# A change to a kernel

A Trainium2 kernel in raw Bass. Each change is traced through the code before it is run; then its result is given, and at the end why.

## The inputs

From the reference program:

~~~python
kernel_name = 'mk_adj_ffn_d2_adj_r2_dc3b48'
~~~

The reference program's inputs, by name, type and shape:

~~~text
x: float32 [32, 256, 128]
adj: float32 [32, 256, 256]
L0_gnn_W_rel: float32 [128, 128]
L0_gnn_b_rel: float32 [128]
L0_gnn_W_root: float32 [128, 128]
L0_gnn_ln_gamma: float32 [128]
L0_gnn_ln_beta: float32 [128]
L0_ffn_Wr: float32 [128, 8]
L0_ffn_br: float32 [8]
L0_ffn_W1: float32 [8, 128, 256]
L0_ffn_b1: float32 [8, 256]
L0_ffn_W2: float32 [8, 256, 128]
L0_ffn_b2: float32 [8, 128]
L0_ffn_gamma: float32 [128]
L0_ffn_beta: float32 [128]
L1_gnn_W_t: float32 [128, 128]
L1_gnn_b_t: float32 [128]
L1_gnn_W_h: float32 [128, 128]
L1_gnn_theta: float32 [128, 128]
L1_ffn_router_w: float32 [8, 128]
L1_ffn_w1: float32 [8, 341, 128]
L1_ffn_w2: float32 [8, 128, 341]
L1_ffn_w3: float32 [8, 341, 128]
~~~

## The kernel

This version passes the check below. Parts that the changes do not touch are left out, as marked.

~~~python
import concourse.bass as bass
from concourse import mybir
from contextlib import ExitStack
P = 128
UNROLL = 4
PEEL = 12
LN_EPS = 1e-5
DEG_EPS = 1e-6
def pipeline(eng, count, lag, step, peel=PEEL, until=None, later=None, start=0):
    whole = count // UNROLL
    for n in range(start, peel):
        step(n, n % UNROLL)
    for first, end, do in ((peel, whole * UNROLL, step),) if until is None else ((peel, until, step), (until, whole * UNROLL, later)):
        with eng.Fori(first // UNROLL, end // UNROLL) as g:
            for u in range(UNROLL):
                do(g * UNROLL + u, u)
    for n in range(whole * UNROLL, count + lag):
        do(n, n % UNROLL)
def for_more(eng, first, end, step):
    with eng.Fori(first // UNROLL, end // UNROLL) as g:
        for u in range(UNROLL):
            step(g * UNROLL + u, u)
# ... lines 23 to 27 left out
def build(nc, x, adj, W_rel, b_rel, W_root, g_gamma, g_beta, Wr, br, W1, b1, W2, b2, f_gamma, f_beta,
# ... lines 29 to 32 left out
    AX = mybir.AxisListType
    B, S, D = x.shape
    T = S // P
    NT = B * T
    E, _, F = W1.shape
    FC = F // P
    K = 2
# ... lines 40 to 43 left out
    BLOCKS = 2
    NTB = NT // BLOCKS
    NGB = NTB * K + E
    NG = BLOCKS * NGB
# ... lines 48 to 51 left out
    with ctx:
# ... lines 53 to 56 left out
        def sem(name):
            return ctx.enter_context(nc.semaphore(name))
# ... lines 59 to 61 left out
        X = sb("X", [P, NT, D])
        HB = B // BLOCKS
# ... lines 64 to 69 left out
        hold = sb("hold", [1, 3])
# ... lines 71 to 81 left out
        ones = sb("ones", [P, P])
# ... lines 83 to 113 left out
        nbc = sb("nbc", [P, BLOCKS * NQ, 2, T])
        tri = sb("tri", [P, P])
        etab = sb("etab", [P, NG])
        etab_i = sb("etab_i", [1, NG + 8], mybir.dt.int32)
        etab_f = sb("etab_f", [1, NG + 8])
        gidx = sb("gidx", [P, NGB])
        tok_id = sb("tok_id", [P, NT])
        pad_row = sb("pad_row", [P, ROW])
        slots_dram = dram("slots_dram", (NG * P, ROW))
        y_dram = dram("y_dram", (K * NT * P, D))
        slot_i = sb("slot_i", [P, NT, K], mybir.dt.int32)
        scatter_i = sb("scatter_i", [P, NG], mybir.dt.int32)
        isk1 = sb("isk1", [P, 4, 1])
        gate = sb("gate", [P, NG])
        W1b = sb("W1b", [P, 4, K, F])
        W2b = sb("W2b", [P, 4, K, FC, D])
        gT = sb("gT", [P, 2, K, FC, S])
# ... lines 131 to 155 left out
        PS = pb("PS", [P, 8, 512])
        ps = [PS[:, i] for i in range(8)]
# ... lines 158 to 169 left out
        w13_raw += [w2flat[:, 2 * K * F:2 * K * F + W13]]
# ... lines 171 to 173 left out
        ajflat = AJ[:].rearrange("p a t s -> p (a t s)")
        dd, oo, mn, ee = [ajflat[:, i * 512:(i + 1) * 512].rearrange("p (a t c) -> p a t c", a=2, t=T) for i in range(4)]
        SR = NTB * E
# ... lines 177 to 182 stand in the diff
            def carve(*shape):
                n = 1
                for d in shape:
# ... lines 186 to 201 left out
        v_ = [in_xp(NTB) for _ in range(8)]
        cnt = [in_xp(E) for _ in range(6)]
# ... lines 204 to 206 left out
        z_y1, z_y2, z_sum = ya[:, 0, 0:2 * D], ybb[:, 0, 0:2 * D], ya[:, 1, 0:2 * D]
        def tokens(t, m):
            return t[:, bass.ds(m * T, T), :]
        def tile(t, m):
            return t[:, bass.ds(m, 1), :].rearrange("p o c -> p (o c)")
        s_id = sem("s_id"); s_ones = sem("s_ones"); s_row = sem("s_row"); s_wg = sem("s_wg"); s_colp = sem("s_colp"); s_col = sem("s_col"); s_cen = sem("s_cen"); s_mix = sem("s_mix"); s_wgp = sem("s_wgp"); s_wgm = sem("s_wgm")
        x_in = [sem(f"x_in{i}") for i in range(4)]
        adj_in = [sem(f"adj_in{i}") for i in range(4)]
        at_ps = sem("at_ps"); at_sb = sem("at_sb"); at_out = [sem(f"at_out{i}") for i in range(4)]
        stat = sem("stat"); pow0 = sem("pow0"); q_rdy = sem("q_rdy")
        ab_a = sem("ab_a"); nb1 = sem("nb1"); f_nb = sem("f_nb"); z_rdy = sem("z_rdy"); xx_rdy = sem("xx_rdy")
        z_ps = sem("z_ps"); hT_rdy = sem("hT_rdy"); hr_ps = sem("hr_ps"); hr_rdy = sem("hr_rdy")
        cv_ps = sem("cv_ps"); cv_read = sem("cv_read"); x1_rdy = sem("x1_rdy"); stat1 = sem("stat1"); q1_rdy = sem("q1_rdy"); pow1 = sem("pow1")
        xp_rdy = sem("xp_rdy"); xp_ps = sem("xp_ps"); xp_sb = sem("xp_sb")
        s_cst = sem("s_cst"); rlink = sem("rlink"); route0_ps = sem("route0_ps"); route0_in = sem("route0_in"); r_sub = sem("r_sub"); r_exp = sem("r_exp")
        r_b2 = sem("r_b2"); r_b2w = sem("r_b2w"); r_b2d = sem("r_b2d"); r_b2b = sem("r_b2b"); r_eidx = sem("r_eidx")
        w_in = [sem(f"w_in{i}") for i in range(4)]
        f_h = sem("f_h"); f_g = sem("f_g"); f_y = sem("f_y"); f_xn = sem("f_xn"); f_xb = sem("f_xb"); f_xbeta = sem("f_xbeta")
        f_sum = sem("f_sum"); f_st = sem("f_st"); f_q = sem("f_q"); f_pow = sem("f_pow"); f_n = sem("f_n"); f_gm = sem("f_gm"); x2_rdy = sem("x2_rdy")
        s_wc = sem("s_wc"); c_deg = sem("c_deg"); c_norm = sem("c_norm")
        ws_in = sem("ws_in")
        wp_ps = sem("wp_ps"); wp_sb = sem("wp_sb")
        at_in = [sem(f"at_in{i}") for i in range(4)]
        c_st = sem("c_st"); c_q = sem("c_q"); c_pow = sem("c_pow"); c_z = sem("c_z"); c_zt = sem("c_zt"); c_xT = sem("c_xT"); c_p = sem("c_p")
# ... lines 231 to 237 stand in the diff
        e_xt = sem("e_xt"); e_xT = sem("e_xT"); e_is = sem("e_is"); e_gate = sem("e_gate"); e_h = sem("e_h"); e_silu = sem("e_silu"); e_hh = sem("e_hh")
        e_ht = sem("e_ht"); e_hT = sem("e_hT"); e_y = sem("e_y"); e_ys = sem("e_ys"); e_sc = [sem(f"e_sc{i}") for i in range(4)]
        o_in = [sem(f"o_in{i}") for i in range(4)]; o_b = sem("o_b"); o_out = [sem(f"o_out{i}") for i in range(4)]
        z_in = sem("z_in"); z_b = sem("z_b"); z_out = sem("z_out")
# ... lines 242 to 251 left out
        LAG4 = M_LGC
        START2 = (0, 2 * HB + M_X3 - 1)
        START3 = (START2[0] + HB, START2[1] + HB)
# ... lines 255 to 260 stand in the diff
            return half * NQ + n - lag - half * HB
        def over_halves(ffn0, gnn1, t):
            for half in range(BLOCKS):
                n = t - START2[half] + half * HB
                if half * HB <= n < (half + 1) * HB + LAG3:
                    ffn0(n, half)
# ... lines 267 to 274 stand in the diff
            sp.dma_start(rows[0:1, :], g_gamma.rearrange("(a c) -> a c", a=1)).then_inc(s_row, 16)
            sp.dma_start(rows[1:2, :], g_beta.rearrange("(a c) -> a c", a=1)).then_inc(s_row, 16)
            sp.dma_start(rows[2:10, :], router_w).then_inc(s_row, 16)
            def load_raw(e):
                for i, w in enumerate((w1, w3)):
# ... lines 280 to 283 left out
            def load(n, u):
                if live(n, 0, B):
                    reused(sp, q_rdy, n, 4, per=3)
                    sp.dma_start(tokens(X, n), x[bass.ds(n, 1)].rearrange("o (p t) c -> p (o t) c", p=P)).then_inc(x_in[u], 16)
                m = n - L_ADJ
                if live(n, L_ADJ, B):
                    v = (u - L_ADJ) % 4
                    reused(sp, at_ps, m, 4)
                    sp.dma_start(AJ[:, v], adj[bass.ds(m, 1)].rearrange("o (p t) j -> p (o t) j", p=P)).then_inc(adj_in[v], 16)
                if isinstance(n, int) and n in range(4, 4 + 2 * E, 2):
                    load_raw(n // 2 - 2)
                m = n - L_STORE
                if live(n, L_STORE, B):
                    v = (u - L_STORE) % 4
                    sp.wait_ge(at_sb, m + 1)
                    sp.dma_start(adjT_dram[bass.ds(m, 1)].rearrange("o p f -> p (o f)"), AT[:, v].rearrange("p t i -> p (t i)")).then_inc(at_out[v], 16)
                if live(n, 0, B):
                    if isinstance(n, int) and n == 1:
                        sp.dma_start(Wr_sb[:], Wr).then_inc(s_cst, 16)
                        for i, w in enumerate((theta, W_h, W_t)):
# ... lines 304 to 310 left out
                    if isinstance(n, int) and n == 0:
# ... lines 312 to 314 left out
            pipeline(sp, B, L_STORE, load, peel=20)
            sp.wait_ge(r_eidx, 1)
            def load_b2(n):
                sp.dma_start(b2b[:, bass.ds(n, 4)].rearrange("p b c -> p (b c)"), b2w_dram[bass.ds(n, 4)].rearrange("b c -> (b c)").unsqueeze(0).to_broadcast([P, 4 * D])).then_inc(r_b2b, 16)
            def load_experts(n):
# ... lines 320 to 327 left out
                for k, e in enumerate((both % E, both // E)):
                    sp.dma_start(W1b[:, u, k], W1[bass.ds(e, 1)].rearrange("o d f -> d (o f)")).then_inc(w_in[u], 16)
                    sp.dma_start(W2b[:, u, k], W2[bass.ds(e, 1)].rearrange("o (c p) d -> p (o c) d", p=P)).then_inc(w_in[u], 16)
# ... lines 331 to 336 left out
            def load_pad(block, part):
                first = (block * NGB + part * (NGB // 4)) * P
                sp.dma_start(slots_dram[first:first + NGB // 4 * P].rearrange("(g p) c -> p g c", p=P),
                             pad_row[:].unsqueeze(1).to_broadcast([P, NGB // 4, ROW])).then_inc(d_pad[block], 16)
            sp.wait_ge(pad_out, 4)
            for half in range(BLOCKS):
                base = half * HB
                for n in range(base + 4 * half, base + HB):
# ... lines 345 to 352 left out
                for n in range(base + 4, base + HB):
                    load_adjT(n)
                    if half == 0 and n >= HB - 4:
                        load_experts(n + 4)
                if half == 0:
                    for n in range(HB, HB + 4):
                        load_adjT(n)
            sp.wait_ge(d_sc[0], 16 * K * NTB)
            def load_slots(n, u):
                reused(sp, e_gate, n, 4, per=2)
                reused(sp, e_xt, n, 4)
                sp.dma_start(XS[:, u], slots_dram[bass.ds(n * P, P)]).then_inc(e_in[u], 16)
            pipeline(sp, NGB, 0, load_slots, peel=4)
            sp.wait_ge(d_sc[1], 16 * K * NTB)
            for_more(sp, NGB, GIVEN, load_slots)
            for u in range(4):
                sp.wait_ge(e_sc[u], 16 * (NGB // 4))
# ... lines 370 to 386 stand in the diff
            sp.wait_ge(z_out, 16 * (NTB // 2))
            def load_y(n, u):
                if live(n, 0, NTB // 4):
                    if not isinstance(n, int) or n >= 4:
                        sp.wait_ge(o_out[u], (n - u) * 4)
                    sp.dma_start(ya[:, u].rearrange("p (b t c) -> p b t c", t=T, c=D), y_dram[bass.ds(n * 4 * P + NTB * P, 4 * P)].rearrange("(b p t) c -> p b t c", p=P, t=T)).then_inc(o_in[u], 16)
                    sp.dma_start(ybb[:, u].rearrange("p (b t c) -> p b t c", t=T, c=D), y_dram[bass.ds(n * 4 * P + (NTB + NT) * P, 4 * P)].rearrange("(b p t) c -> p b t c", p=P, t=T)).then_inc(o_in[u], 16)
            pipeline(sp, NTB // 4, 0, load_y, peel=4)
        @block.gpsimd
        def _(gp):
# ... lines 397 to 399 left out
            gp.memset(ones[:], 1.0).then_inc(s_ones, 1)
# ... lines 401 to 409 left out
            gp.iota(gidx[:], pattern=[[1, NGB]], base=0, channel_multiplier=0, allow_small_or_imprecise_dtypes=True).then_inc(pad_out, 1)
            gp.iota(tok_id[:].rearrange("p (b t) -> p b t", t=T), pattern=[[T * P, B], [1, T]], base=0, channel_multiplier=T, allow_small_or_imprecise_dtypes=True).then_inc(pad_out, 1)
            gp.affine_select(out=tri[:], in_=ones[:], compare_op=ALU.is_gt, fill=0.0, base=0,
# ... lines 413 to 417 left out
            def step(n, u):
                if live(n, 0, B):
# ... lines 420 to 423 left out
                    gp.tensor_tensor(ab[:, u, 0], q[:, u, 0], ones[:, 0:T], ALU.add)
                    gp.tensor_tensor(ab[:, u, 1], q[:, u, 0], nm[:, u], ALU.mult).then_inc(ab_a, 1)
                m = n - L_XX
                if live(n, L_XX, B):
# ... lines 428 to 430 left out
                    for t in range(T):
                        last = gp.tensor_scalar(xx[:, v, t], X[:, m * T + t], ab[:, v, 0, t:t + 1], ab[:, v, 1, t:t + 1], ALU.mult, ALU.add)
                    last.then_inc(xx_rdy, 1)
                m = n - L_X1
                if live(n, L_X1, B):
                    gp.wait_ge(q1_rdy, (m + 1) * 2)
                    gp.tensor_tensor(rstd1[:, bass.ds(m * T, T)], q1[:, (u - L_X1) % 2], minus_half[:, 0:T], ALU.pow).then_inc(pow1, 1)
                    gp.wait_ge(pow1, m + 1)
                    gp.tensor_tensor(bias1[:, bass.ds(m * T, T)], rstd1[:, bass.ds(m * T, T)], nm1[:, (u - L_X1) % 2], ALU.mult).then_inc(nb1, 1)
            for n in range(B + LAG1):
                step(n, n % UNROLL)
# ... lines 442 to 448 left out
            def ffn0(n, half):
# ... lines 450 to 455 left out
                if within(n, L_SUM, half):
                    v = m % 4
                    reused(gp, x2_rdy, m, 4)
                    gp.tensor_tensor(xbeta[:, v], tokens(X, m), fbet[:].unsqueeze(1).to_broadcast([P, T, D]), ALU.add).then_inc(f_xbeta, 1)
# ... lines 460 to 463 left out
            def dispatch(j, ks=range(K)):
                gp.wait_ge(q_done, 1 + j // NTB)
                for k in ks:
                    gp.indirect_dma_start(slots_dram, bass.IndirectOffsetOnAxis(ap=slot_i[:, j, k:k + 1].bitcast(mybir.dt.uint32), axis=0),
                                          rows_sb[:, j], None).then_inc(d_sc[j // NTB], 16)
            def gnn1(n, half):
                m = n - M_Z
                if within(n, M_Z, half) and half == 0:
# ... lines 472 to 474 left out
                    for t in range(T):
                        last = gp.tensor_scalar(z[:, m % 2, t], X[:, m * T + t], rstd[:, at, 0, t:t + 1], nbc[:, at, 0, t:t + 1], ALU.mult, ALU.add)
                    last.then_inc(c_z, 1)
                m = n - M_X3
                if within(n, M_X3, half) and half == 0:
                    gp.wait_ge(c_exp, m + 1)
                    gp.wait_ge(c_t2, m + 1)
                    gp.tensor_tensor(tokens(X, m), tokens(X, m), ee[:, m % 2], ALU.add).then_inc(x3_rdy, 1)
# ... lines 483 to 493 left out
            for t in range(TICKS):
                over_halves(ffn0, gnn1, t)
# ... lines 496 to 502 stand in the diff
                v = m % 4
                gp.wait_ge(e_ys, m + 1)
                if m >= 4:
                    gp.wait_ge(e_sc[v], m // 4 * 16)
# ... lines 507 to 514 stand in the diff
        @block.scalar
        def _(act):
            act.wait_ge(s_colp, 1)
# ... lines 518 to 525 left out
            def step(n, u):
                m = n - L_XPT
                if live(n, L_XPT, B):
                    act.wait_ge(xp_ps, m + 1)
                    act.activation(X0T[:, bass.ds(m * S, S)], ps_xp[:, 0:S], ACT.Identity, accum_out=tok_sum[:, bass.ds(m, 1)]).then_inc(xp_sb, 1)
                m = n - L_XP
                if live(n, L_XP, B):
# ... lines 533 to 535 left out
                    for t in range(T):
                        last = act.activation(xp[:, v % 2, t], tile(X, m * T + t), ACT.Identity, scale=rstd1[:, bass.ds(m * T + t, 1)], bias=bias1[:, bass.ds(m * T + t, 1)])
# ... lines 538 to 545 left out
                if live(n, L_AT, B):
# ... lines 547 to 549 left out
                    if not isinstance(m, int) or m >= 4:
# ... lines 551 to 558 left out
            def turned_out(e):
# ... lines 560 to 564 left out
                act.activation(w2T[0:HL, e, HC - 1], p2[0:HL, (HC - 1) * D:HC * D], ACT.Copy).then_inc(wp_sb, 1)
            pipeline(act, B, LAG1 - 2, step)
            for n in range(B + LAG1 - 2, B + LAG1):
                turned_out(n - (B + LAG1 - 2))
                step(n, n % UNROLL)
# ... lines 570 to 583 left out
            def ffn0(n, half):
# ... lines 585 to 591 left out
                if within(n, 0, half):
# ... lines 593 to 602 left out
                    for k in range(K):
                        act.wait_ge(f_h, n * K + k + 1)
                        for c in range(FC):
                            act.activation(gT[:, n % 2, k, c], ps[2 + n % 2 * K + k][:, c * S:(c + 1) * S], ACT.Gelu, bias=b1s[:, n, k, c:c + 1]).then_inc(f_g, 1)
            def route_exp(b):
                act.wait_ge(q_sub, b + 1)
                act.activation(R_of[b][1], R_of[b][0], ACT.Exp).then_inc(q_exp, 1)
# ... lines 610 to 658 left out
            def ffn1(n, u):
                m = n - N_MUL
                if live(n, N_MUL, NG):
                    v = (u - N_MUL) % 4
                    act.wait_ge(e_h, m + 1)
                    reused(act, e_hh, m, 2)
                    act.activation(sg[:, v % 2], ps[1 + v % 2][:, 0:H], ACT.Silu).then_inc(e_silu, 1)
                m = n - N_Y
                if live(n, N_Y, NG):
                    v = (u - N_Y) % 4
                    act.wait_ge(e_y, m + 1)
                    act.wait_ge(e_gate, (m + 1) * 2)
                    if not isinstance(m, int) or m >= RING:
                        act.wait_ge(e_sc[v], (m - v) * 4 + 16 - RING * 4)
                    act.activation(YS[:, m % RING] if isinstance(m, int) else YS[:, bass.ds(m % RING, 1)].rearrange("p o c -> p (o c)"), ps[6 + v % 2][:, 0:D], ACT.Copy, scale=gate[:, bass.ds(m, 1)]).then_inc(e_ys, 1)
                m = n - N_HT
                if live(n, N_HT, NG):
                    v = (u - N_HT) % 4
                    act.wait_ge(e_ht, m + 1)
                    reused(act, e_y, m, 2)
                    act.activation(hhT[:, v % 2].rearrange("p c s -> p (c s)"), ps[5][:, 0:HC * P], ACT.Copy).then_inc(e_hT, 1)
# ... lines 680 to 684 left out
            def store(n, u):
                act.wait_ge(o_b, n * 2 + 2)
                act.dma_start(out[bass.ds(n * 2 + B // BLOCKS, 2)].rearrange("b (p t) c -> p b t c", p=P), ya[:, u].rearrange("p (b t c) -> p b t c", t=T, c=D)).then_inc(o_out[u], 16)
            pipeline(act, NTB // 4, 0, store, peel=4)
            for u in range(4):
                act.wait_ge(o_out[u], 16 * (NTB // 16))
            act.wait_ge(z_out, 16 * (NTB // 2))
        @block.vector
        def _(dve):
# ... lines 694 to 701 left out
            def step(n, u):
# ... lines 703 to 706 left out
                if new:
                    held(x_in[u], (n - u) * 4 + 16)
                    for t in range(T):
                        dve.bn_stats(st[:, u % 2, t], tile(X, n * T + t)).then_inc(stat, 1)
                if old:
                    dve.wait_ge(xx_rdy, m + 1)
                    dve.wait_ge(cv_ps, m + 1)
                    dve.scalar_tensor_tensor(tokens(X, m), pc[:, :, 0:D], 0.0, xx[:, v], ALU.max, ALU.add).then_inc(x1_rdy, 1)
# ... lines 715 to 718 left out
                if old:
                    dve.wait_ge(x1_rdy, m + 1)
                    dve.tensor_scalar(deg[:, bass.ds(m * T, T)], pc[:, :, D:D + 1].rearrange("p t o -> p (t o)"), 1.0, None, ALU.mult).then_inc(cv_read, 1)
                    for t in range(T):
                        dve.bn_stats(st1[:, v % 2, t], tile(X, m * T + t)).then_inc(stat1, 1)
# ... lines 724 to 784 left out
            dve.tensor_copy(ohT[:], ps[3][0:E, 128:128 + K * B]).then_inc(route0_in, 1)
# ... lines 786 to 795 left out
            for c in range(FC):
                dve.tensor_copy(b1s[:, :, :, c:c + 1].rearrange("p b k o -> p k (b o)"), ps[7][:, 256 + c * K * B:256 + (c + 1) * K * B].rearrange("p (k b) -> p k b", k=K))
            dve.wait_ge(route0_ps, PS_DENSE)
            link(dve.tensor_copy(wk[:].rearrange("p b k -> p k b"), ps[3][:, 384:384 + K * B].rearrange("p (k b) -> p k b", k=K)))
            dve.tensor_copy(wd8[:], ps[3][0:E, 448:448 + B]).then_inc(route0_in, 1)
            dve.memset(hold[:], 0.0).then_inc(route0_in, 1)
            def ffn0(n, half):
# ... lines 803 to 805 left out
                py = ps[(1, 6)[m % 2]].rearrange("p (k t c) -> p k t c", k=K, t=T)
# ... lines 807 to 816 left out
                if old:
                    dve.wait_ge(f_gm, k + 1)
                    dve.wait_ge(f_xbeta, k + 1)
                    dve.tensor_tensor(tokens(X, k), yb[:, w], xbeta[:, w], ALU.add).then_inc(x2_rdy, 1)
# ... lines 821 to 831 left out
            def qlink_(ins):
                qlinks[0] += 1
                ins.then_inc(qlink, 1)
                dve.wait_ge(qlink, qlinks[0])
            def oe(v, n=NTB):
                return v.unsqueeze(2).to_broadcast([P, n, E])
            def ot(v, n=NTB):
                return v.unsqueeze(1).to_broadcast([P, n, E])
            def of_block(t, b):
                return t[:, b * NTB:(b + 1) * NTB]
            top = [v_[2], v_[3]]
            def route_logits(b):
                R = R_of[b]
                dve.wait_ge(c_lg, (b + 1) * HB)
                qlink_(dve.tensor_reduce(v_[0], lgt[b], AX.X, ALU.max))
# ... lines 847 to 915 stand in the diff
                qlink_(dve.tensor_scalar(etab_f[:, N_Y + b * NGB:N_Y + (b + 1) * NGB], etab_b[0:1], float(E), None, ALU.mult))
                now = etab_f[:, N_H + b * NGB:N_H + (b + 1) * NGB]
                qlink_(dve.tensor_tensor(now, now, etab_b[0:1], ALU.add))
                qlink_(dve.tensor_copy(etab_i[:, steps], etab_f[:, steps]))
                if b == 0:
                    qlink_(dve.memset(etab_i[:, 0:N_H], 0))
# ... lines 922 to 927 stand in the diff
                m = n - M_LGC
                if within(n, M_LGC, half):
                    at = m % HB * T
# ... lines 931 to 935 left out
                if within(n, M_X3, half) and half > 0:
                    dve.wait_ge(c_exp, j + 1)
                    dve.wait_ge(c_t2, j + 1)
                    dve.tensor_tensor(tokens(X, j), tokens(X, j), ee[:, j % 2], ALU.add).then_inc(x3_rdy, 1)
                if new:
                    dve.wait_ge(x2_rdy, n + 1)
                    for t in range(T):
                        dve.bn_stats(stc[:, at % 2, 0, t], X[:, n * T + t]).then_inc(c_st, 1)
# ... lines 944 to 953 left out
                if old:
                    held(x3_rdy, k + 1, 1)
                    for t in range(T):
                        dve.bn_stats(stc[:, at % 2, 1, t], X[:, k * T + t]).then_inc(c_st3, 1)
# ... lines 958 to 977 left out
                if mid:
# ... lines 979 to 981 left out
                    dve.scalar_tensor_tensor(tokens(X, m), oo[:, m % 2], 0.0, tokens(X, m), ALU.max, ALU.add).then_inc(c_t2, 1)
            for t in range(TICKS):
                over_halves(ffn0, gnn1, t)
                if t == ROUTING:
                    dve.wait_ge(pad_out, 6)
# ... lines 987 to 1012 stand in the diff
                    v = (u - N_MUL) % 4
                    dve.wait_ge(e_silu, m + 1)
                    reused(dve, e_ht, m, 2)
                    dve.tensor_tensor(hh[:, v % 2, 0:H], ps[3 + v % 2][:, 0:H], sg[:, v % 2], ALU.mult).then_inc(e_hh, 1)
                m = n - N_XT
                if live(n, N_XT, NG):
                    v = (u - N_XT) % 4
                    dve.wait_ge(e_xt, m + 1)
                    reused(dve, e_h, m, 2)
                    dve.tensor_copy(xsT[:, v % 2], ps[0][:, 0:P]).then_inc(e_xT, 1)
                    dve.tensor_scalar(isk1[:, v], XS[:, v, D + 2:D + 3], etab[:, bass.ds(m, 1)], None, ALU.is_equal).then_inc(e_is, 1)
                m = n - N_XT
                if live(n, N_XT, NG):
                    v = (u - N_XT) % 4
# ... lines 1027 to 1046 stand in the diff
                dve.wait_ge(o_in[u], (n - u) * 8 + 32)
                dve.tensor_tensor(ybb[:, u], ybb[:, u], ya[:, u], ALU.add).then_inc(o_b, 1)
                dve.wait_ge(o_b, n * 2 + 1)
                dve.tensor_tensor(ya[:, u], ybb[:, u], X[:, bass.ds(n * 4 + NTB, 4), :].rearrange("p t c -> p (t c)"), ALU.add).then_inc(o_b, 1)
            pipeline(dve, NTB // 4, 0, last_sum, peel=4)
        @block.tensor
        def _(pe):
# ... lines 1054 to 1107 left out
            def turn(e):
# ... lines 1109 to 1114 left out
                if e >= 2:
                    pe.wait_ge(wp_sb, e - 1)
# ... lines 1117 to 1124 left out
            pipeline(pe, B, LAG1 - 3, step)
            for n in range(B + LAG1 - 3, B + LAG1):
                turn(n - (B + LAG1 - 3)) if n < B + LAG1 - 1 else None
                step(n, n % UNROLL)
# ... lines 1129 to 1134 left out
            pe.matmul(ps[3][0:B, 0:E], ones[0:B, 0:B], rt[3][:], start=True, stop=True).then_inc(route0_ps, 1)
# ... lines 1136 to 1138 left out
            pe.matmul(ps[7][:, 64:64 + B], ones[0:B, :], each_e[:, 0], start=True, stop=False)
            pe.matmul(ps[7][:, 64:64 + B], times_E[:], each_e[:, 1], start=False, stop=True).then_inc(route0_ps, 1)
            for k in range(K):
# ... lines 1142 to 1145 left out
            for c in range(FC):
                last = pe.matmul(ps[7][:, 256 + c * K * B:256 + (c + 1) * K * B], b1_sb[:, c * P:(c + 1) * P], ohT[:], start=True, stop=True)
            last.then_inc(route0_ps, 1)
            pe.wait_ge(route0_in, IN_WEIGHT)
            pe.matmul(ps[3][:, 384:384 + K * B], ones[0:B, :], each_w[:].rearrange("p k b -> p (k b)"), start=True, stop=True)
# ... lines 1151 to 1155 left out
            pe.wait_ge(wp_sb, E)
# ... lines 1157 to 1164 left out
            def ffn0(n, half):
                if within(n, 0, half):
                    if n == HB:
                        pe.wait_ge(c_pr, HB)
                    pe.wait_ge(w_in[n % 4], n // 4 * 64 + 64)
                    reused(pe, f_g, n, 2, per=K * FC)
                    for k in range(K):
                        for c in range(FC):
                            last = pe.matmul(ps[2 + n % 2 * K + k][:, c * S:(c + 1) * S], W1b[:, n % 4, k, c * P:(c + 1) * P], X0T[:, n * S:(n + 1) * S], start=True, stop=True)
                        last.then_inc(f_h, 1)
                m = n - L_Y
                if within(n, L_Y, half):
                    if m == HB:
                        pe.wait_ge(c_o, HB * 3)
                    pe.wait_ge(f_g, (m + 1) * K * FC)
                    reused(pe, f_sum, m, 2, per=2)
                    for k in range(K):
                        for t in range(T):
                            at = (k * T + t) * D
                            for c in range(FC):
                                last = pe.matmul(ps[(1, 6)[m % 2]][:, at:at + D], gT[:, m % 2, k, c, t * P:(t + 1) * P], W2b[:, m % 4, k, c], start=(c == 0), stop=(c == FC - 1))
                    last.then_inc(f_y, 1)
# ... lines 1187 to 1194 stand in the diff
                    at = nth(n, M_ZT, half)
                    if at > 0:
                        pe.wait_ge(c_xT, at)
# ... lines 1198 to 1204 stand in the diff
                    if second:
                        m = n - M_Z3T
                        pe.wait_ge(c_z3, m + 1)
# ... lines 1208 to 1229 left out
                if within(n, M_P, half):
                    at = nth(n, M_P, half)
                    pp = PS[:, 2 + 2 * (m % 2):4 + 2 * (m % 2)]
                    if m % HB == 0:
                        pe.wait_ge(c_wc, 1)
                        pe.wait_ge(f_sum, (m + HB) * 2)
# ... lines 1236 to 1238 left out
                        last = pe.matmul(pp[:, t, 0:3 * D], turned[:, at % 2, t * P:(t + 1) * P], Wc[:].rearrange("p a c -> p (a c)"), start=True, stop=True)
                    last.then_inc(c_p, 1)
            for t in range(TICKS):
# ... lines 1242 to 1250 stand in the diff
                e_of_h, e_of_y = both % E, both // E
                m = n - N_Y
                if live(n, N_Y, NG):
                    v = (u - N_Y) % 4
                    pe.wait_ge(e_hT, m + 1)
                    reused(pe, e_ys, m, 2)
                    for c in range(HC):
                        h = P if c < HC - 1 else HL
                        last = pe.matmul(ps[6 + v % 2][:, 0:D], hhT[0:h, v % 2, c], w2T[0:h, bass.ds(e_of_y, 1), c].rearrange("p o d -> p (o d)"), start=(c == 0), stop=(c == HC - 1))
                    last.then_inc(e_y, 1)
                m = n - N_XT
                if live(n, N_XT, NG):
# ... lines 1263 to 1268 stand in the diff
                    v = (u - N_HT) % 4
                    pe.wait_ge(e_hh, m + 1)
                    reused(pe, e_hT, m, 1)
                    for c in range(HC):
                        last = pe.transpose(ps[5][:, c * P:(c + 1) * P], hh[:, v % 2, c * P:(c + 1) * P], ident[:])
                    last.then_inc(e_ht, 1)
                m = n - N_H
                if live(n, N_H, NG):
                    v = (u - N_H) % 4
                    pe.wait_ge(e_xT, m + 1)
                    reused(pe, e_silu, m, 2)
# ... lines 1280 to 1286 stand in the diff
def kernel(**inputs):
    import numpy as _np
    import concourse.bacc as _bacc
# ... lines 1290 to 1301 left out
~~~

## The check

Each version is built for the chip and then run in the instruction-level simulator with its race detector on. The run must end, and the outputs must be finite and agree with the reference within bounds. A version can fail by a data race, a semaphore race, a deadlock, NaN or inf, wrong values, a read of memory that it has not written, or a refusal by the build. The simulator fills memory that was never written with NaN and refuses most reads of bytes that still belong to an earlier tile.

## Change 1, to the kernel above

~~~diff
--- before.py
+++ after.py
@@ -177,6 +177,7 @@
         b2half = [b2flat[:, b * 8 * SR:(b + 1) * 8 * SR] for b in range(BLOCKS)]
         lgt = [h[:, 0:SR].rearrange("p (t e) -> p t e", e=E) for h in b2half]
         R_of = [[h[:, SR * (i + 1):SR * (i + 2)].rearrange("p (t e) -> p t e", e=E) for i in range(7)] for h in b2half]
+        ranks_in = [(ps[0][:, 0:SR], ps[0][:, SR:2 * SR]), (ps[0][:, P:P + SR], ps[6][:, P:P + SR])]
         etmp_of = [h[:, SR * 3:SR * 3 + NGB * E].rearrange("p (g e) -> p g e", e=E) for h in b2half]
         def carver(flat):
             at = [0]
@@ -231,7 +232,7 @@
         c_f1 = sem("c_f1"); c_pr = sem("c_pr"); c_hom = sem("c_hom"); c_o = sem("c_o"); c_mn = sem("c_mn"); c_exp = sem("c_exp")
         c_t2 = sem("c_t2"); x3_rdy = sem("x3_rdy"); c_st3 = sem("c_st3"); c_z3 = sem("c_z3"); c_nb = sem("c_nb"); c_wcp = sem("c_wcp"); c_wc = sem("c_wc");
         c_lgp = sem("c_lgp"); c_lg = sem("c_lg")
-        qlink = sem("qlink"); q_sub = sem("q_sub"); q_exp = sem("q_exp"); q_M = sem("q_M"); q_rank = sem("q_rank"); q_read = sem("q_read"); q_done = sem("q_done"); q_etab = sem("q_etab")
+        qlink = sem("qlink"); q_sub = sem("q_sub"); q_exp = sem("q_exp"); q_M = sem("q_M"); q_rank = sem("q_rank"); q_took = sem("q_took"); q_read = sem("q_read"); q_done = sem("q_done"); q_etab = sem("q_etab")
         pad_out = sem("pad_out"); d_pad = [sem(f"d_pad{i}") for i in range(BLOCKS)]
         d_sc = [sem(f"d_sc{i}") for i in range(BLOCKS)]
         e_in = [sem(f"e_in{i}") for i in range(4)]
@@ -255,6 +256,7 @@
         TICKS = START3[1] + HB + LAG4
         ROUTING = START3[0] + HB + LAG4 - 1
         ROUTED = ROUTING + 5
+        DISPATCHED = TICKS - 6
         def within(n, lag, half):
             return half * HB <= n - lag < (half + 1) * HB
         def nth(n, lag, half):
@@ -267,8 +269,11 @@
                 n = t - START3[half] + half * HB
                 if half * HB <= n < (half + 1) * HB + LAG4:
                     gnn1(n, half)
-        GIVEN = NG - 2 * NTB
-        SPREAD = 56
+        PER_SUM = 3
+        GIVEN = NG - PER_SUM * HB
+        RANKS1 = 9
+        DISPATCH1 = 17
+        UNROLLED = 28
         N_XT, N_H, N_MUL, N_HT, N_Y, N_SC = 1, 2, 3, 4, 5, 6
         @block.sync
         def _(sp):
@@ -370,17 +375,16 @@
             def store_sum(j):
                 sp.wait_ge(z_b, j * 2 + 2)
                 sp.dma_start(out[bass.ds(j, 1)].rearrange("b (p t) c -> p (b t) c", p=P), z_sum.rearrange("p (t c) -> p t c", c=D)).then_inc(z_out, 16)
-            def load_slots_and_y(n, u):
-                load_slots(n, u)
-                if u == 1:
-                    j = (n - 1 - GIVEN) // 4
-                    if not isinstance(n, int):
+            def load_first_y(j):
+                for k, ybuf in enumerate((z_y1, z_y2)):
+                    sp.dma_start(ybuf.rearrange("p (t c) -> p t c", c=D), y_dram[j * T * P + k * NT * P:(j + 1) * T * P + k * NT * P].rearrange("(p t) c -> p t c", p=P)).then_inc(z_in, 16)
+            for n in range(GIVEN, NG):
+                load_slots(n, n % UNROLL)
+                if (n - GIVEN) % PER_SUM == 0:
+                    j = (n - GIVEN) // PER_SUM
+                    if j > 0:
                         store_sum(j - 1)
-                    for k, ybuf in enumerate((z_y1, z_y2)):
-                        sp.dma_start(ybuf.rearrange("p (t c) -> p t c", c=D), y_dram[bass.ds(j * T * P + k * NT * P, T * P)].rearrange("(p t) c -> p t c", p=P)).then_inc(z_in, 16)
-            for u in range(UNROLL):
-                load_slots_and_y(GIVEN + u, u)
-            for_more(sp, GIVEN + 4, NG, load_slots_and_y)
+                    load_first_y(j)
             store_sum(NTB // 2 - 1)
             for u in range(4):
                 sp.wait_ge(e_sc[u], 16 * (NG // 4))
@@ -496,7 +500,7 @@
                 if t == ROUTED:
                     gp.wait_ge(d_pad[0], 4 * 16)
                 if t >= ROUTED:
-                    for j in range((t - ROUTED) * NTB // (TICKS - ROUTED), (t - ROUTED + 1) * NTB // (TICKS - ROUTED)):
+                    for j in range((t - ROUTED) * NTB // (DISPATCHED - ROUTED), min((t - ROUTED + 1) * NTB // (DISPATCHED - ROUTED), NTB)):
                         dispatch(j)
             gp.wait_ge(d_pad[1], 4 * 16)
             def give(m):
@@ -507,8 +511,8 @@
                 gp.indirect_dma_start(y_dram, bass.IndirectOffsetOnAxis(ap=scatter_i[:, m:m + 1].bitcast(mybir.dt.uint32), axis=0),
                                       YS[:, m % RING], None, bounds_check=K * NT * P - 1, oob_is_err=False).then_inc(e_sc[v], 16)
             for n in range(NG + N_SC):
-                if n < SPREAD:
-                    for i in range(n * NTB * K // SPREAD, (n + 1) * NTB * K // SPREAD):
+                if n >= DISPATCH1:
+                    for i in range((n - DISPATCH1) * 11 // 4, min((n - DISPATCH1 + 1) * 11 // 4, NTB * K)):
                         dispatch(NTB + i // K, (i % K,))
                 if n >= N_SC:
                     give(n - N_SC)
@@ -847,69 +851,79 @@
                 dve.tensor_tensor(R[0], lgt[b], oe(v_[0]), ALU.subtract).then_inc(q_sub, 1)
             def route_probs(b):
                 R = R_of[b]
-                hot = [R[2], R[3]]
                 dve.wait_ge(q_exp, b + 1)
                 qlink_(dve.tensor_reduce(v_[0], R[1], AX.X, ALU.add))
                 qlink_(dve.reciprocal(v_[1], v_[0]))
                 qlink_(dve.tensor_tensor(R[0], R[1], oe(v_[1]), ALU.mult))
-            def route_top(b, k):
+            def top_mask(b, k):
                 R = R_of[b]
-                hot = [R[2], R[3]]
                 qlink_(dve.tensor_reduce(top[k], R[0], AX.X, ALU.max))
                 qlink_(dve.tensor_tensor(R[1], R[0], oe(top[k]), ALU.is_equal))
+            def top_first(b, k):
+                R = R_of[b]
                 qlink_(dve.tensor_tensor(R[1], R[1], ot(rank_e[:]), ALU.mult))
                 qlink_(dve.tensor_reduce(v_[4 + k], R[1], AX.X, ALU.max))
-                qlink_(dve.tensor_tensor(hot[k], R[1], oe(v_[4 + k]), ALU.is_equal))
+            def top_hot(b, k):
+                R = R_of[b]
+                qlink_(dve.tensor_tensor(R[2 + k], R[1], oe(v_[4 + k]), ALU.is_equal))
                 if k == 0:
-                    qlink_(dve.scalar_tensor_tensor(R[0], hot[k], -2.0, R[0], ALU.mult, ALU.add))
+                    qlink_(dve.scalar_tensor_tensor(R[0], R[2], -2.0, R[0], ALU.mult, ALU.add))
             def route_chosen(b):
                 R = R_of[b]
-                hot = [R[2], R[3]]
-                dve.tensor_tensor(R[4], hot[0], hot[1], ALU.add).then_inc(q_M, 1)
+                dve.tensor_tensor(R[4], R[2], R[3], ALU.add).then_inc(q_M, 1)
+            def route_gates(b):
                 qlink_(dve.tensor_tensor(v_[0], top[0], top[1], ALU.add))
                 qlink_(dve.tensor_scalar(v_[1], v_[0], 1e-9, None, ALU.add))
                 qlink_(dve.reciprocal(v_[0], v_[1]))
                 qlink_(dve.tensor_tensor(v_[6], top[0], v_[0], ALU.mult))
                 qlink_(dve.tensor_tensor(v_[7], top[1], v_[0], ALU.mult))
+            def route_payload(b):
                 dve.tensor_copy(col(of_block(rows_sb, b), D), v_[7])
                 dve.tensor_tensor(col(of_block(rows_sb, b), D + 1), v_[6], v_[7], ALU.subtract)
                 dve.tensor_scalar(col(of_block(rows_sb, b), D + 2), v_[4], -1.0, float(E), ALU.mult, ALU.add)
                 dve.tensor_scalar(col(of_block(rows_sb, b), D + 3), of_block(tok_id, b), float(NT * P), None, ALU.add)
-            def route_counts(b):
+            def ranks_taken(b):
                 R = R_of[b]
-                hot = [R[2], R[3]]
                 dve.wait_ge(q_rank, b + 1)
-                tot = ps[0][:, NTB * E:2 * NTB * E].rearrange("p (t e) -> p t e", e=E)
-                qlink_(dve.tensor_copy(R[5], tot))
+                qlink_(dve.tensor_copy(R[5], ranks_in[b][1].rearrange("p (t e) -> p t e", e=E)))
+                qlink_(dve.tensor_copy(R[0], ranks_in[b][0].rearrange("p (t e) -> p t e", e=E)))
+                dve.memset(hold[:], 0.0).then_inc(q_took, 1)
+            def counts_scan(b):
+                R = R_of[b]
                 for e in range(E):
                     dve.tensor_tensor_scan(col(R[6], e), ones[:, 0:NTB], col(R[5], e), 0.0, ALU.mult, ALU.add).then_inc(q_read, 1)
+            def counts_tiles(b):
+                R = R_of[b]
                 dve.wait_ge(q_read, (b + 1) * E)
                 qlink_(dve.tensor_tensor(R[5], R[6], R[5], ALU.subtract))
                 last_t = R[6][:, NTB - 1:NTB].rearrange("p o e -> p (o e)")
                 qlink_(dve.tensor_scalar(cnt[0], last_t, float(P - 1), None, ALU.add))
                 qlink_(dve.tensor_copy(cnt_i, cnt[0]))
                 qlink_(dve.tensor_scalar(cnt_i, cnt_i, P.bit_length() - 1, None, ALU.logical_shift_right))
+            def counts_first(b):
                 qlink_(dve.tensor_copy(cnt[1], cnt_i))
                 qlink_(dve.tensor_tensor_scan(cnt[2], ones[:, 0:E], cnt[1], 0.0, ALU.mult, ALU.add))
                 qlink_(dve.tensor_tensor(cnt[3], cnt[2], cnt[1], ALU.subtract))
                 qlink_(dve.tensor_scalar(cnt[4], cnt[3], float(P), float(b * NGB * P), ALU.mult, ALU.add))
-            def route_slots(b):
+            def slots_all(b):
                 R = R_of[b]
-                hot = [R[2], R[3]]
                 qlink_(dve.tensor_tensor(R[5], R[5], ot(cnt[4]), ALU.add))
-                qlink_(dve.tensor_tensor(R[5], ps[0][:, 0:NTB * E].rearrange("p (t e) -> p t e", e=E), R[5], ALU.add))
-                for k in range(K):
-                    qlink_(dve.tensor_tensor(R[6], R[5], hot[k], ALU.mult))
-                    qlink_(dve.tensor_reduce(v_[k], R[6], AX.X, ALU.add))
-                    qlink_(dve.tensor_copy(col(of_block(slot_i, b), k), v_[k]))
-                dve.memset(hold[:], 0.0).then_inc(q_done, 1)
-            def route_table(b):
+                qlink_(dve.tensor_tensor(R[5], R[0], R[5], ALU.add))
+            def slots_of(b, k):
                 R = R_of[b]
-                hot = [R[2], R[3]]
+                qlink_(dve.tensor_tensor(R[6], R[5], R[2 + k], ALU.mult))
+                qlink_(dve.tensor_reduce(v_[k], R[6], AX.X, ALU.add))
+                qlink_(dve.tensor_copy(col(of_block(slot_i, b), k), v_[k]))
+                if k == K - 1:
+                    dve.memset(hold[:], 0.0).then_inc(q_done, 1)
+            def table_after(b):
+                qlink_(dve.tensor_tensor(etmp_of[b], oe(gidx[:], NGB), ot(cnt[2], NGB), ALU.is_ge))
+            def table_expert(b):
                 etab_b = etab[:, b * NGB:(b + 1) * NGB]
-                qlink_(dve.tensor_tensor(etmp_of[b], oe(gidx[:], NGB), ot(cnt[2], NGB), ALU.is_ge))
                 qlink_(dve.tensor_reduce(etab_b, etmp_of[b], AX.X, ALU.add))
                 qlink_(dve.tensor_scalar(etab_b, etab_b, float(E - 1), None, ALU.min))
+            def table_steps(b):
+                etab_b = etab[:, b * NGB:(b + 1) * NGB]
                 steps = slice(b * NGB + N_H, (b + 1) * NGB + N_Y)
                 if b == 0:
                     qlink_(dve.memset(etab_f[:], 0.0))
@@ -922,6 +936,27 @@
                 else:
                     qlink_(dve.memset(etab_i[:, NG + N_Y:], 0))
                 dve.memset(hold[:], 0.0).then_inc(q_etab, 1)
+            def of_chosen(b):
+                route_chosen(b)
+                route_gates(b)
+                route_payload(b)
+            def of_top(b, k):
+                top_mask(b, k)
+                top_first(b, k)
+                top_hot(b, k)
+            def of_counts(b):
+                ranks_taken(b)
+                counts_scan(b)
+                counts_tiles(b)
+                counts_first(b)
+            def of_slots(b):
+                slots_all(b)
+                slots_of(b, 0)
+                slots_of(b, 1)
+            def of_table(b):
+                table_after(b)
+                table_expert(b)
+                table_steps(b)
             def col(t, c):
                 return t[:, :, c:c + 1].rearrange("p t c -> p (t c)")
             def gnn1(n, half):
@@ -987,26 +1022,52 @@
                     route_logits(0)
                 if t == ROUTING + 1:
                     route_probs(0)
-                    route_top(0, 0)
+                    of_top(0, 0)
                 if t == ROUTING + 2:
-                    route_top(0, 1)
-                    route_chosen(0)
+                    of_top(0, 1)
+                    of_chosen(0)
                 if t == ROUTING + 3:
-                    route_counts(0)
+                    of_counts(0)
                 if t == ROUTING + 4:
-                    route_slots(0)
+                    of_slots(0)
                 if t == ROUTING + 5:
-                    route_table(0)
+                    of_table(0)
             dve.wait_ge(f_xb, B)
+            route_logits(1)
             qlink_(dve.memset(hh[:, :, H:HC * P], 0.0))
-            route_logits(1)
-            route_probs(1)
-            route_top(1, 0)
-            route_top(1, 1)
-            route_chosen(1)
-            route_counts(1)
-            route_slots(1)
-            route_table(1)
+            def second_route(n):
+                if n == 1:
+                    route_probs(1)
+                elif n in (2, 5):
+                    top_mask(1, n // 3)
+                elif n in (3, 6):
+                    top_first(1, n // 3 - 1)
+                elif n in (4, 7):
+                    top_hot(1, n // 3 - 1)
+                    if n == 7:
+                        route_chosen(1)
+                elif n == 8:
+                    route_gates(1)
+                elif n == RANKS1:
+                    ranks_taken(1)
+                elif n == RANKS1 + 1:
+                    route_payload(1)
+                elif n == RANKS1 + 2:
+                    counts_scan(1)
+                elif n == RANKS1 + 3:
+                    counts_tiles(1)
+                elif n == RANKS1 + 4:
+                    counts_first(1)
+                elif n == RANKS1 + 5:
+                    slots_all(1)
+                elif n in (RANKS1 + 6, RANKS1 + 7):
+                    slots_of(1, n - RANKS1 - 6)
+                elif n == RANKS1 + 8:
+                    table_after(1)
+                elif n == RANKS1 + 9:
+                    table_expert(1)
+                elif n == RANKS1 + 10:
+                    table_steps(1)
             def ffn1(n, u):
                 m = n - N_MUL
                 if live(n, N_MUL, NG):
@@ -1027,20 +1088,21 @@
                     dve.wait_ge(e_is, m + 1)
                     dve.scalar_tensor_tensor(gate[:, bass.ds(m, 1)], isk1[:, v], XS[:, v, D + 1:D + 2], XS[:, v, D:D + 1], ALU.mult, ALU.add).then_inc(e_gate, 1)
                     dve.scalar_tensor_tensor(scatter_i[:, bass.ds(m, 1)], isk1[:, v], -float(NT * P), XS[:, v, D + 3:D + 4], ALU.mult, ALU.add).then_inc(e_gate, 1)
-            pipeline(dve, GIVEN, 0, ffn1)
-            def ffn1_and_sum(n, u):
-                ffn1(n, u)
-                if u == 3:
-                    j = (n - 3 - GIVEN) // 4
-                    dve.wait_ge(z_in, j * 32 + 32)
-                    if not isinstance(n, int):
-                        dve.wait_ge(z_out, j * 16)
-                    dve.tensor_tensor(z_sum, z_y1, z_y2, ALU.add).then_inc(z_b, 1)
-                    dve.wait_ge(z_b, j * 2 + 1)
-                    dve.tensor_tensor(z_sum, z_sum, X[:, bass.ds(j * T, T), :].rearrange("p t c -> p (t c)"), ALU.add).then_inc(z_b, 1)
-            for u in range(UNROLL):
-                ffn1_and_sum(GIVEN + u, u)
-            for_more(dve, GIVEN + 4, NG, ffn1_and_sum)
+            for n in range(UNROLLED):
+                ffn1(n, n % UNROLL)
+                second_route(n)
+            for_more(dve, UNROLLED, GIVEN, ffn1)
+            def first_sum(j):
+                dve.wait_ge(z_in, j * 32 + 32)
+                if j > 0:
+                    dve.wait_ge(z_out, j * 16)
+                dve.tensor_tensor(z_sum, z_y1, z_y2, ALU.add).then_inc(z_b, 1)
+                dve.wait_ge(z_b, j * 2 + 1)
+                dve.tensor_tensor(z_sum, z_sum, X[:, j * T:(j + 1) * T, :].rearrange("p t c -> p (t c)"), ALU.add).then_inc(z_b, 1)
+            for n in range(GIVEN, NG):
+                ffn1(n, n % UNROLL)
+                if (n - GIVEN) % PER_SUM == PER_SUM - 1:
+                    first_sum((n - GIVEN) // PER_SUM)
             for n in range(NG, NG + N_SC):
                 ffn1(n, n % UNROLL)
             def last_sum(n, u):
@@ -1187,8 +1249,8 @@
             def ranks(b):
                 chosen = R_of[b][4].rearrange("p t e -> p (t e)")
                 pe.wait_ge(q_M, b + 1)
-                pe.matmul(ps[0][:, 0:NTB * E], tri[:], chosen, start=True, stop=True)
-                pe.matmul(ps[0][:, NTB * E:2 * NTB * E], ones[:], chosen, start=True, stop=True).then_inc(q_rank, 1)
+                pe.matmul(ranks_in[b][0], tri[:], chosen, start=True, stop=True)
+                pe.matmul(ranks_in[b][1], ones[:], chosen, start=True, stop=True).then_inc(q_rank, 1)
             def gnn1(n, half):
                 first, second = within(n, M_ZT, half), within(n, M_Z3T, half)
                 if first or second:
@@ -1198,7 +1260,7 @@
                     if first:
                         m = n - M_ZT
                         if m == HB:
-                            pe.wait_ge(q_done, 1)
+                            pe.wait_ge(q_took, 1)
                         pe.wait_ge(c_z, m + 1)
                         for t in range(T):
                             last = pe.transpose(ps[0][:, t * P:(t + 1) * P], z[:, m % 2, t], ident[:])
@@ -1242,9 +1304,7 @@
                 if t == ROUTING + 3:
                     ranks(0)
                 over_halves(ffn0, gnn1, t)
-            ranks(1)
-            pe.wait_ge(q_etab, BLOCKS)
-            pe.wait_ge(wp_sb, E)
+            pe.wait_ge(q_etab, 1)
             pe.wait_ge(wp_sb, E)
             def ffn1(n, u):
                 both = pe.value_load(etab_i[0:1, bass.ds(n, 1)], min_val=0, max_val=E * E - 1)
@@ -1263,6 +1323,8 @@
                     v = (u - N_XT) % 4
                     pe.wait_ge(e_in[v], (m - v) * 4 + 16)
                     reused(pe, e_xT, m, 1)
+                    if isinstance(n, int) and n == RANKS1 + 1:
+                        pe.wait_ge(q_took, BLOCKS)
                     pe.transpose(ps[0][:, 0:P], XS[:, v, 0:D], ident[:]).then_inc(e_xt, 1)
                 m = n - N_HT
                 if live(n, N_HT, NG):
@@ -1280,7 +1342,17 @@
                     reused(pe, e_hh, m, 2)
                     pe.matmul(ps[1 + v % 2][:, 0:H], xsT[:, v % 2], w1T[:, bass.ds(e_of_h, 1)].rearrange("p o h -> p (o h)"), start=True, stop=True)
                     pe.matmul(ps[3 + v % 2][:, 0:H], xsT[:, v % 2], w3T[:, bass.ds(e_of_h, 1)].rearrange("p o h -> p (o h)"), start=True, stop=True).then_inc(e_h, 1)
-            pipeline(pe, NG, N_SC, ffn1)
+            for n in range(UNROLLED):
+                ffn1(n, n % UNROLL)
+                if n == RANKS1:
+                    pe.wait_ge(e_xT, n)
+                    pe.wait_ge(e_ys, n - N_Y + 1)
+                    ranks(1)
+            for_more(pe, UNROLLED, NGB, ffn1)
+            pe.wait_ge(q_etab, BLOCKS)
+            for_more(pe, NGB, NG, ffn1)
+            for n in range(NG, NG + N_SC):
+                ffn1(n, n % UNROLL)
 _INS = ['x', 'adj', 'L0_gnn_W_rel', 'L0_gnn_b_rel', 'L0_gnn_W_root', 'L0_gnn_ln_gamma', 'L0_gnn_ln_beta', 'L0_ffn_Wr',
         'L0_ffn_br', 'L0_ffn_W1', 'L0_ffn_b1', 'L0_ffn_W2', 'L0_ffn_b2', 'L0_ffn_gamma', 'L0_ffn_beta', 'L1_gnn_W_t',
         'L1_gnn_b_t', 'L1_gnn_W_h', 'L1_gnn_theta', 'L1_ffn_router_w', 'L1_ffn_w1', 'L1_ffn_w2', 'L1_ffn_w3']
~~~

### Trace

1. The hunks in order.
- `ranks_in`: block 0 keeps ps[0] columns 0:SR and SR:2SR. Block 1 gets ps[0][P:P+SR] and ps[6][P:P+SR].
- New semaphore `q_took`.
- `DISPATCHED = TICKS - 6`.
- `PER_SUM`, `GIVEN`, `RANKS1`, `DISPATCH1` and `UNROLLED` replace the old `GIVEN` and `SPREAD`.
- SP: first-half y loads are unrolled, one per three groups, using z_in, z_b, z_out.
- GpSimd: block 0 dispatch is compressed, and block 1 dispatch starts at n=17.
- DVE: the route is cut into pieces. Both rank results are copied to R[5] and R[0], then q_took rises. Block 1's route is interleaved with ffn1.
- DVE sums: every third step from GIVEN.
- PE: `ranks` uses ranks_in. m==HB waits on q_took. ffn1 starts on q_etab 1, ranks(1) follows n=9, and q_etab 2 is awaited at NGB.

2. Sizes. `out[bass.ds(n * 2 + ...)]` beside four tiles gives T=2. Router rows 2:10 give E=8. Old block 0 ranks filled 2*NTB*8 columns, so NTB<=32. With B=32: HB=16, NTB=32, NGB=72, NG=144, SR=256. GIVEN=144-48=96. The boundaries 28, 72, 96 and 144 are all multiples of 4, so `first // UNROLL` drops no step. ranks_in for block 1 spans columns 128..384, inside a 512-column bank.

3. Block 0 ranks. `ranks_taken(0)` waits q_rank 1 and copies ps[0] to R[5] and R[0], each through qlink_, and then `memset(hold).then_inc(q_took, 1)`. Is R[0] still needed as probabilities? Its last reader is top_mask(0,1), which is earlier and linked. `slots_all` then adds R[0] and R[5], both in SBUF and both on 128 partitions. PE's first half-1 transpose into ps[0] waits q_took 1, by which time DVE no longer reads ps[0]. q_done is not needed for that bank any more.

4. The etmp overlap. etmp starts at 3*SR=768 and ends at 1344, over R[2], R[3] and 64 columns of R[4]. `table_after(1)` runs at n=17, after slots_of at 15 and 16 read R[2] and R[3], and after q_rank 2 showed PE done with R[4]. R[0], at 256..512, is clear of it.

5. Order of the block 1 pieces: n=1 probs; n=2,5 give k=0,1 by n//3; n=3,6 give 0,1; n=4,7 give 0,1; n=7 raises q_M to 2; n=8 gates; 9 taken; 10 payload; 11 scan; 12 tiles; 13 first; 14 slots_all; 15,16 slots; 17,18,19 table. The payload at 10 reads v_[4], v_[6] and v_[7]. Between 8 and 10 only R[5], R[0] and hold are written. slots_of writes v_[0] and v_[1] later. All 20 pieces lie below UNROLLED=28.

6. ps[0] and ps[6] around ranks(1). After ffn1(9), PE has done transposes m=0..8 and y products m=0..4. `pe.wait_ge(e_xT, 9)` covers the DVE reads of ps[0]. `e_ys >= 9-5+1=5` covers ScalarE reads of y 0..4, whose last sits in ps[6]. At n=10 the y product m=5 goes to ps[7]. The transpose into ps[0] then waits q_took 2. The next ps[6] write is at n=11, after that wait in program order. Do DVE copies of bank 0 or 6 meet any PE write? Other PE work at n=10 comes after the q_took wait except y in ps[7], so none does. Start flags clear bits in both banks, but no accumulation group is open there.

7. Deadlock at n=9. PE waits e_xT 9: DVE ffn1(9) does m=8, needing e_h for m=6 (PE n=8), and e_silu 7 from ScalarE m=6. e_ys 5 needs e_y 5 (PE n=9) and e_gate 10 (DVE n=5). If RING were 4, e_sc[0]>=16 needs give(0), at GpSimd n=6 before any block 1 dispatch. q_M 2 came at DVE n=7. DVE then waits q_rank 2 only after ffn1(9). No cycle.

8. Probabilities: q_exp 2 is awaited at n=1. ScalarE's route_exp(1) call is left out. Since the old PE began ffn1 only after q_etab 2, that call had to precede ScalarE's first e_h wait, so it can run.

9. Block 1 dispatch. Index (n-17)*11//4 runs 0, 2, 5 ... At n=40 it is 63 to min(66,64), and at n=41 it is 66 to 64, empty. That makes 64 dispatches, and SP's target 16*64 is met. The first waits q_done 2, raised at DVE n=16. That step needs PE and ScalarE near n=16, whose ring waits need gives well below 11, and GpSimd has issued gives 0..10 before n=17. SP holds at load 72 for d_sc[1]. The last dispatches need only about 34 gives, so they finish.

10. Block 0 dispatch: ticks from ROUTED to DISPATCHED cover all 32 j, and beyond that the lower bound is at least NTB, so each range is empty. q_done 1 is set at ROUTING+4.

11. etab_i. Block 1 steps write 74..149 and the memset 149..152, while PE reads only n<72 before q_etab 2. A read at n<=71 needs experts n-2 and n-5, block 0 entries, written under q_etab 1. Columns 74..77 hold block 0's E multiple and receive block 1's addition, as intended. DVE reads etab[m] for m>=72 long after n=18.

12. Sums. SP at 96 loads y(0). DVE sums after n=98, needing slots up to 97, and load 97 follows y(0) without a wait on sums. At 99 SP waits z_b 2, which comes from that sum. Sum(1) waits z_in 64 and z_out 16, so z_sum is stored before the overwrite. y(1) is loaded after z_b 2, so its buffers have been read. Last: y(15) at 141, sum at 143, final store_sum(15). The y rows are covered by `e_sc[u] >= 16*18`, now after load 95, and give(71) needs PE n=76, transposing at most slot 75, already loaded.

13. The removed PE wait. q_etab 2 also kept ffn1 behind the last readers of gnn1 banks. H products into ps[1..4] need e_xT 1, issued by DVE after f_xb B and `c_lg (b+1)*HB` in route_logits(1), so these stand behind the end of gnn1. Only the transpose at n=1 into ps[0] runs earlier. The z transposes in ps[0] are read under c_xT, which PE waits for between transposes (`wait_ge(c_xT, at)`). The last reads and the logits bank are in left-out lines, so no fault can be shown there.

14. Overlays. Whether xsT, sg, hh or YS share bytes with R_of[1], v_ or cnt, now live during ffn1 steps 1..19, depends on left-out carving lines. The printed lines put v_ and cnt in xp and R in b2flat, and show no ffn1 buffer in either.

15. Weighing. Every printed handshake closes. The riskiest new access is ranks(1) in banks 0 and 6 in the middle of ffn1, closed by `pe.wait_ge(e_xT, n)` and `pe.wait_ge(e_ys, n - N_Y + 1)` before and `pe.wait_ge(q_took, BLOCKS)` after. The remaining doubt is an unseen overlay or the last reader of bank 0, which would appear as a data race. The forecast is a pass.

Verdict before the run: it passes the check (chance of passing: 77 in 100).

### Result

The version passed the check. It also gave the right result on a Trainium2 chip.

## Why change 1 passed

A near version failed with a data race:

~~~text
PsumBankConflict: PSUM bank conflict (core 0): DVE READ(PS) and the earlier PE WRITE(PS) both use PSUM bank 0, partitions 0-31, and nothing orders them: the earlier instruction is PE instruction #1435 and engine DVE is only synchronized with PE instructions through #1431.
Prior Instruction I-12100 :  PE Matmult wait:S[e_xT]>=9 out=[dt.float32@PS_set:[[4096, 128], [1, 128]]] in=[dt.float32@ident_set:[[128, 128], [1, 128]], dt.float32@W2b_set+132:[[2048, 128], [1, 128]]] start_tensor_calc=True stop_tensor_calc=True is_transpose=True tile_size=(128, 128) tile_position=(0, 0)  update:S[e_xt]++1
[cut]
~~~

From that version to this one:

~~~diff
--- before.py
+++ after.py
@@ -1324,4 +1324,6 @@
                     pe.wait_ge(e_in[v], (m - v) * 4 + 16)
                     reused(pe, e_xT, m, 1)
+                    if isinstance(n, int) and n == RANKS1 + 1:
+                        pe.wait_ge(q_took, BLOCKS)
                     pe.transpose(ps[0][:, 0:P], XS[:, v, 0:D], ident[:]).then_inc(e_xt, 1)
                 m = n - N_HT
~~~

The weakest place is the stretch right after `ranks(1)`, which now runs in the middle of ffn1. It writes `ranks_in[1]`, in `ps[0]` and `ps[6]`, and PE's next step transposes into `ps[0][:, 0:P]`. The columns are disjoint (the ranks start at column P), but both lie in bank 0, and the PSUM page guards by bank and quadrant, not by address.

The transpose at n=10 has m=9. Its own wait, `reused(pe, e_xT, m, 1)`, is the `S[e_xT]>=9` in the near version's message. That count is already met by `pe.wait_ge(e_xT, n)` at n == RANKS1, and it covers only DVE's earlier reads. DVE copies the ranks out after its own `ffn1(9)`, having waited only for `q_rank`. So instruction #1435 could write bank 0 beside that copy. The message gives DVE's synchronization with PE as reaching only #1431, likely the rank matmul that raises `q_rank`. The DVE read is likely the copy of `ranks_in[1][0]` into `R[0]`.

The added `pe.wait_ge(q_took, BLOCKS)` holds the transpose until both copies are done. It also comes before the n=11 write of `ps[6]`. DVE raises `q_took` before its `ffn1(10)`, so the wait closes no cycle.

The trace in hindsight. The forecast was right. Step 6 decided it: it names the transpose at n=10, the `e_xT` 9 wait, the next `ps[6]` write at n=11 and the `q_took` wait that orders both. Step 7 rightly finds no cycle. Recounted: 64 block 1 dispatches end at n=40, etmp ends at 1344, and the last sum is at n=143. Steps 8, 13 and 14 rest partly on left-out lines (`route_exp(1)`'s call, bank 0's last gnn1 reader, overlays). For these inputs the pass settles those doubts in the simulator; on the chip the correct result is evidence only.

To carry over. When a PSUM result is moved into the middle of a pipelined loop, find the next PE write to each bank it uses, even in other columns, and check that this write waits for the reader's copy rather than for a count already met.
